# A change to a kernel

A Trainium2 kernel in raw Bass. Each change is traced through the code before it is run; then its result is given, and at the end why.

## The inputs

From the reference program:

~~~python
kernel_name = 'mk_gnn_ffn_d1_gnn_r8_7a2eb6'
~~~

The reference program's inputs, by name, type and shape:

~~~text
x: float32 [1250, 1024]
src: int32 [40000]
dst: int32 [40000]
L0_gnn_W_self0: float32 [1024, 1024]
L0_gnn_W_neigh0: float32 [1024, 1024]
L0_gnn_b0: float32 [1024]
L0_gnn_W_self1: float32 [1024, 1024]
L0_gnn_W_neigh1: float32 [1024, 1024]
L0_gnn_b1: float32 [1024]
L0_ffn_rw1: float32 [1024, 1024]
L0_ffn_rb1: float32 [1024]
L0_ffn_rw2: float32 [1024, 8]
L0_ffn_rb2: float32 [8]
L0_ffn_ew1: float32 [8, 1024, 256]
L0_ffn_eb1: float32 [8, 256]
L0_ffn_ew2: float32 [8, 256, 1024]
L0_ffn_eb2: float32 [8, 1024]
~~~

## The kernel

This version passes the check below. Parts that the changes do not touch are left out, as marked.

~~~python
from contextlib import ExitStack
import concourse.bass as bass
from concourse import mybir
F32 = mybir.dt.float32
F32R = mybir.dt.float32r
BF16 = mybir.dt.bfloat16
F16 = mybir.dt.float16
I32 = mybir.dt.int32
U16 = mybir.dt.uint16
ALU = mybir.AluOpType
ACT = mybir.ActivationFunctionType
AX = mybir.AxisListType
ds = bass.ds
N = 1250
D = 1024
P = 125
NT = N // P
KT = D // 128
E = 40000
NCH = E // P
G = 4
W = 25
NW = N // W
KW = NT * W
SPAN = 1024
# ... lines 26 to 31 stand in the diff
HID = 256
TOP = 2
M = 256
# ... lines 35 to 41 stand in the diff
    deepest = max(lag for lag, _ in stages)
    loops = (n - deepest - 1) // 2
    def plain(t):
        for lag, part in stages:
            if 0 <= t - lag < n:
# ... lines 47 to 49 left out
    with e.Fori(0, loops) as r:
# ... lines 51 to 58 left out
def build(nc, I, out):
    ctx = ExitStack()
    with ctx:
        prog = {k: [] for k in ("sync", "scalar", "vector", "gpsimd", "tensor")}
        def on(engine):
            return prog[engine].append
        def sem(name):
            return ctx.enter_context(nc.semaphore(name))
        top = nc.sbuf_base + (-nc.sbuf_base) % 32
        R_H, R_A, R_ACC, R_SLAB, R_WORK = (top + x for x in (0, 80000, 130016, 155040, 179616))
        R_CONST = R_WORK + 25344
        class Region:
            def __init__(self, at):
                self.at = at
            def __call__(self, name, shape, dt):
# ... lines 74 to 77 left out
                self.at += size + (-size) % 32
                return t
        C = Region(R_CONST)
        ident = C("ident", [128, 128], F32)
        ones = C("ones", [128, 128], F32)
        bias = C("bias", [128, 3, KT], F32)
        ones_r = C("ones_r", [P, 128], F32R)
        rw2 = C("rw2", [128, KT, NX], F32)
        mv = C("mv", [P, 2, 2], F32)
        stats = C("stats", [P, 2, 2, 6], F32)
        rstd = C("rstd", [P, 2, 4], F32)
# ... lines 89 to 94 stand in the diff
        adj = Region(R_A)("adj", [P, NT, N], F32R)
        adj_f = adj[:].bitcast(F32)
        S = Region(R_WORK)
        src_hot = S("src_hot", [P, 2, G, P], BF16)
        key_hot = S("key_hot", [P, 2, G, KW], BF16)
        seq_i = S("seq_i", [P, KW], I32)
        seq16 = S("seq16", [P, KW], F16)
        dcol = S("dcol", [P, NCH], F32)
        scol = S("scol", [P, NCH + G], F32)
        key = S("key", [P, NCH + G], F32)
# ... lines 105 to 107 left out
        junk = S("junk", [P, NCH], F32)
        src_now = S("src_now", [P, 2, G], F32)
        key_now = S("key_now", [P, 2, G], F32)
        counted = S("counted", [P, 2, KW], F32)
# ... lines 112 to 115 left out
        window = S("window", [P, FAST], F32)
# ... lines 117 to 119 left out
        col = S("col", [P, 16], F32)
        assert S.at <= R_CONST
        S = Region(R_ACC + 16384)
# ... lines 123 to 126 left out
        S = Region(R_CONST + 3072)
        tabj = S("tabj", [1, FAST], I32)
        tabc = S("tabc", [1, FAST], I32)
        L = Region(R_ACC)
        xn = L("xn", [P, 2, D], F32)
        xin = L("xin", [P, 2, D], F32)
        L = Region(R_SLAB)
        w_raw = L("w_raw", [128, 2, KT, 128], F32)
        w_hi = L("w_hi", [128, 2, KT, 128], F32R)
        w_lo = L("w_lo", [128, 2, KT, 128], F32R)
        L = Region(R_WORK)
        yT = L("yT", [128, N], F32)
        self_part = L("self_part", [128, N], F32)
        dinv_row = L("dinv_row", [128, N], F32)
        y_hi = L("y_hi", [P, NT, 128], F32R)
        y_lo = L("y_lo", [P, NT, 128], F32R)
        L = Region(R_ACC)
# ... lines 144 to 150 stand in the diff
        rb2b = S("rb2b", [P, NX], F32)
        eb1c = S("eb1c", [128, NX * HK], F32)
        ids_i = S("ids_i", [128, NS * SUB], I32)
        id_now = S("id_now", [128, 2, SUB], I32)
        slot_now = S("slot_now", [P, 2, TOP], I32)
# ... lines 156 to 159 left out
        S = Region(R_WORK)
        before = S("before", [P, P], F32)
# ... lines 162 to 174 left out
        first = S("first", [P, NX], F32)
# ... lines 176 to 181 left out
        S = Region(R_H)
# ... lines 183 to 194 left out
        gate_T = S("gate_T", [NX, N], F32)
        eb2 = S("eb2", [NX, D], F32)
        assert S.at <= R_WORK
        S = Region(R_WORK)
        o_rows = S("o_rows", [128, 2, SUB, D], F32)
        assert S.at <= R_CONST
        S = Region(R_H)
        pick = S("pick", [P, 2, TOP, D], F32)
        r_rows = S("r_rows", [P, 2, D], F32)
# ... lines 204 to 210 stand in the diff
        s_id = sem("s_id")
        s_rb2 = sem("s_rb2")
        s_ones = sem("s_ones")
        s_none = sem("s_none")
        s_small = [sem(f"s_small{i}") for i in range(6)]
        def wait_apart(e, sem, value):
            e.wait_ge(sem, value)
            e.sem_inc(s_none, 1)
        @on("gpsimd")
        def _(e):
            e.memset(ident[:], 0.0).then_inc(s_id, 1)
# ... lines 222 to 227 left out
        def _(e):
            e.dma_start(s_rows[:], I["src"].rearrange("(t p n) -> p t n", p=80, n=P)).then_inc(s_small[1], 16)
            for b, name in enumerate(("L0_gnn_b0", "L0_gnn_b1", "L0_ffn_rb1")):
                e.dma_start(bias[:, b, :], I[name].rearrange("(k p) -> p k", p=128),
                            allow_slow_non_contiguous=True).then_inc(s_small[3 + b], 16)
# ... lines 233 to 237 left out
        s_etp = sem("s_etp")
# ... lines 239 to 241 left out
        def _(e):
            e.dma_start(d_rows[:], I["dst"].rearrange("(t p n) -> p t n", p=80, n=P)).then_inc(s_small[0], 16)
            e.dma_start(d_seq[:], I["dst"].rearrange("(p n) -> p n", p=P)).then_inc(s_seq, 16)
            e.wait_ge(s_dn, 1)
            e.dma_start(d_next[0:P - 1, :], I["dst"][1:1 + (P - 1) * NCH].rearrange("(p n) -> p n", p=P - 1)).then_inc(s_next, 16)
            e.dma_start(d_next[P - 1:P, 0:NCH - 1], I["dst"][1 + (P - 1) * NCH:E].rearrange("(p n) -> p n", p=1)).then_inc(s_next, 16)
# ... lines 248 to 263 left out
        def _(e):
# ... lines 265 to 269 left out
            def link(ins):
                n[0] += 1
                ins.then_inc(s_tb, 1)
                e.wait_ge(s_tb, n[0])
# ... lines 274 to 302 left out
            e.wait_ge(s_etp, 4)
            link(e.tensor_copy(first_, ps[0:NW, 4, 0:1]))
            link(e.scalar_tensor_tensor(out=o, in0=first_, scalar=-float(G), in1=c0, op0=ALU.mult, op1=ALU.add))
            e.sem_inc(s_ecast, 1)
            e.wait_ge(s_etp, 5)
            link(e.tensor_copy(dd, ps[0:NW, 4, 8:9]))
            link(e.tensor_scalar(past[:], step_n[0:NW, :], first_, None, ALU.is_ge))
            link(e.tensor_scalar(past_d[:], past[:], dd, None, ALU.mult))
            e.sem_inc(s_ecast, 1)
            e.wait_ge(s_next, 32)
            e.wait_ge(s_seq, 16)
            link(e.tensor_tensor(junk[:], d_seq[:], d_next[:], ALU.is_gt))
            link(e.tensor_reduce(col[:, 8:9], junk[:], AX.X, ALU.add))
            e.sem_inc(s_ecast, 1)
# ... lines 317 to 327 stand in the diff
        @on("tensor")
        def _(e):
            e.wait_ge(s_id, 2)
            e.wait_ge(s_ones, 1)
            def turn(i, rows):
                e.wait_ge(s_ecast, i + 1)
                for t in range(4):
                    mm = e.transpose(ps[0:P, i, 80 * t:80 * t + 80], rows[:, t, :], ident[0:80, 0:80])
                mm.then_inc(s_etp, 1)
            turn(0, d_rowf)
            e.wait_ge(s_tb, 1)
            for bank, row in ((2, 0), (3, P - 1)):
                mm = e.matmul(ps[0:NW, bank, 0:NCH], ident[0:P, row:row + 1].to_broadcast([P, NW]), dcol[:],
                              start=True, stop=True)
            mm.then_inc(s_etp, 1)
# ... lines 343 to 354 left out
        def split_slab(e, u, loaded, value, done):
            wait_apart(e, loaded, value)
            e.tensor_copy(w_hi[:, u, :, :], w_raw[:, u, :, :]).then_inc(done, 1)
        def rest_slab(e, u, done, value):
            e.wait_ge(done, value)
            e.tensor_tensor(w_lo[:, u, :, :], w_raw[:, u, :, :], w_hi[:, u, :, :].bitcast(F32), ALU.subtract).then_inc(done, 1)
        def product(e, bank, u, wait, full):
            for c, (a, w) in enumerate(COLS):
                wait(c)
                passes = ((w_hi, h_hi), (w_hi, h_lo), (w_lo, h_hi))
                n = 0
                for k in range(KT):
                    for wt, ht in passes:
                        n += 1
                        mm = e.matmul(ps[:, bank + c, 0:w], wt[:, u, k, :], ht[:, k, a:a + w],
# ... lines 370 to 376 stand in the diff
            w_ok = [sem(f"{tag}_wok{u}") for u in range(2)]
            @on("sync")
            def _(e):
                loadable(e)
                for u, w in enumerate((w_neigh, w_self)):
                    e.dma_start(w_raw[:, u, :, :], view(w)[:, :, 0:128]).then_inc(w_in[u], 16)
# ... lines 383 to 394 stand in the diff
            x_in = [sem(f"{tag}_in{u}") for u in range(2)]
            st = sem(f"{tag}_st")
            sq = sem(f"{tag}_sq")
            xr = sem(f"{tag}_xr")
            tp = sem(f"{tag}_tp")
            hi = sem(f"{tag}_hi")
            lo = sem(f"{tag}_lo")
# ... lines 402 to 404 left out
            def _(e):
                free(e)
                e.sem_inc(xr, 2)
                def load(i, u):
                    e.dma_start(rows(i, u), src[ds(i * P, P), :]).then_inc(x_in[u], 16)
                def store(i, u):
                    e.wait_ge(xr, i + 3)
                    e.dma_start(t_out[ds(i * P, P), :], xn[:, u, :]).then_inc(t_st[u], 16)
# ... lines 413 to 477 left out
            def _(e):
# ... lines 479 to 481 left out
                def head(i, u, q):
                    e.wait_ge(xr, i + 3)
                    for g in range(2):
# ... lines 485 to 488 left out
                        mm.then_inc(tp, 1)
                pipeline(e, NT, (0, head))
            if kept is not None:
                @on("gpsimd")
                def _(e):
                    def add(i, u, q):
                        e.wait_ge(xr, i + 3)
                        e.tensor_tensor(rows(i, u), rows(i, u), xn[:, u, :], ALU.add).then_inc(sm, 1)
                    pipeline(e, NT, (0, add))
            return dict(lo=(lo, 2 * NT + 4), t_st=t_st, sm=(sm, NT + 2))
        ln0 = layer_norm("ln0", I["x"], lambda e: None)
        s_az = sem("s_az")
        s_acc = sem("s_acc")
# ... lines 502 to 589 stand in the diff
        def sums(e, ones_, adj_):
            for c, (a, w) in enumerate(COLS):
                for k in range(NT):
                    mm = e.matmul(ps[:, 3 + c, 0:w], ones_, adj_[:, k, a:a + w], start=(k == 0), stop=(k == NT - 1))
                mm.then_inc(s_deg, 1)
# ... lines 595 to 600 stand in the diff
            with e.If(big):
                sums(e, ones[0:P, :], adj_f)
            with e.Else():
                e.sem_inc(s_deg, 3)
        @on("vector")
# ... lines 606 to 624 stand in the diff
            agg_out = sem(f"{tag}_aggout")
            t_full = sem(f"{tag}_tfull")
            t_hi = sem(f"{tag}_thi")
            t_free = sem(f"{tag}_tfree")
            sp_free = sem(f"{tag}_spfree")
            u_done = sem(f"{tag}_udone")
# ... lines 631 to 637 stand in the diff
            def _(e):
                with e.Fori(1, KT) as m:
                    for u, w in enumerate((w_neigh, w_self)):
                        e.wait_ge(w_ok[u], 2 * m)
                        e.dma_start(w_raw[:, u, :, :], view(w)[:, :, ds(m * 128, 128)]).then_inc(w_in[u], 16)
            @on("gpsimd")
            def _(e):
                with e.Fori(1, KT) as m:
                    for u, full, n in ((0, x_full, 3 * m), (1, z_full, 6 * m - 3)):
                        e.wait_ge(full, n)
                        split_slab(e, u, w_in[u], 16 * m + 16, w_ok[u])
                        rest_slab(e, u, w_ok[u], 2 * m + 1)
# ... lines 650 to 656 stand in the diff
                def neigh(m):
                    e.wait_ge(w_ok[0], 2 * m + 2)
                    product(e, 0, 0, lambda c: e.wait_ge(x_free, 3 * m + c + 1), x_full)
                def own(m):
                    e.wait_ge(w_ok[1], 2 * m + 2)
                    product(e, 3, 1, lambda c: e.wait_ge(agg_out, 3 * m + c + 1), z_full)
                def turn(n0, source, partitions, width):
                    for g, (t, n) in enumerate(GROUPS):
                        e.wait_ge(t_free, n0 + g // 2)
                        for i in range(n):
# ... lines 667 to 717 stand in the diff
                        e.activation(yT[:, a:a + w], ps[:, c, 0:w], ACT.Copy).then_inc(x_free, 1)
                def own(m):
                    for c, (a, w) in enumerate(COLS):
                        e.wait_ge(z_full, 6 * m + c + 1)
                        wait_apart(e, sp_free, 3 * m + c + 1)
                        e.activation(self_part[:, a:a + w], ps[:, 3 + c, 0:w], ACT.Identity,
                                     bias=bias[:, b, ds(m, 1)]).then_inc(own_out, 1)
                def high(m):
                    for g, (t, n) in enumerate(GROUPS):
                        e.wait_ge(t_full, T * m + g + 1)
# ... lines 728 to 750 stand in the diff
                step(0, first=True)
# ... lines 752 to 759 stand in the diff
                def low(m):
                    for g, (t, n) in enumerate(GROUPS):
                        e.wait_ge(t_hi, 3 * m + g + 1)
# ... lines 763 to 770 stand in the diff
                        e.wait_ge(agg_out, 3 * m + c + 1 + 3)
                        e.tensor_tensor(layer_out[:, a:a + w], layer_out[:, a:a + w], self_part[:, a:a + w], ALU.add)\
                            .then_inc(u_done, 1)
                        e.wait_ge(u_done, 3 * m + c + 1)
                        e.sem_inc(sp_free, 1)
                def residual(m):
                    e.wait_ge(x_in, 16 * m + 16)
                    e.wait_ge(st, 16 * m + 16)
                    for g, (t, n) in enumerate(GROUPS):
                        e.wait_ge(t_full, T * m + 3 + g + 1)
                        e.tensor_tensor(x2_slab[:, t:t + n, :], ps[0:P, 6 + g % 2, 0:128 * n].rearrange("p (k n) -> p k n", k=n),
# ... lines 782 to 842 stand in the diff
        rw1_view = I["L0_ffn_rw1"].rearrange("(k p) n -> p k n", p=128)
        @on("sync")
        def _(e):
            e.dma_start(rw2[:], I["L0_ffn_rw2"].rearrange("(k p) n -> p k n", p=128)).then_inc(s_small[2], 16)
            for u in range(2):
                e.wait_ge(l1["w_ok"][u], 2 * KT)
                e.dma_start(w_raw[:, u, :, :], rw1_view[:, :, 128 * u:128 * u + 128]).then_inc(r_in[u], 16)
        @on("gpsimd")
        def _(e):
            e.wait_ge(l1["z_full"][0], 6 * (KT - 1) + 3)
            for u in range(2):
                split_slab(e, u, r_in[u], 16, r_ok)
                rest_slab(e, u, r_ok, 2 * u + 1)
        ln2 = layer_norm("ln2", x2_d, lambda e: e.wait_ge(l1["st"], 16 * KT + 16), t_d, x2_all)
# ... lines 857 to 862 left out
        def _(e):
            with e.Fori(1, KT // 2) as q:
                for u in range(2):
                    e.wait_ge(r_ok, 4 * q + 2 * u - 2)
                    e.dma_start(w_raw[:, u, :, :], rw1_view[:, :, ds(q * 256 + 128 * u, 128)]).then_inc(r_in[u], 16)
        @on("gpsimd")
        def _(e):
            with e.Fori(1, KT // 2) as q:
                for u in range(2):
                    e.wait_ge(r_full, 6 * q + 3 * u)
                    split_slab(e, u, r_in[u], 16 * q + 16, r_ok)
                    rest_slab(e, u, r_ok, 4 * q + 2 * u + 1)
# ... lines 875 to 908 left out
        def _(e):
            normed(e)
            e.memset(hidden[:, 0, :], 0.0).then_inc(r_zero, 1)
            e.wait_ge(r_log, KT + 2)
        b_st = sem("b_st")
        @on("sync")
        def _(e):
            e.wait_ge(*ln2["sm"])
            e.dma_start(r_d.rearrange("(t p) n -> p t n", p=P), x2_all[:]).then_inc(b_st, 16)
# ... lines 918 to 932 left out
        def _(e):
            e.dma_start(rb2b[:], I["L0_ffn_rb2"].partition_broadcast(P)).then_inc(s_rb2, 16)
            e.dma_start(eb1c[:], I["L0_ffn_eb1"].rearrange("e (k p) -> p (e k)", p=128),
                        allow_slow_non_contiguous=True).then_inc(g_eb, 16)
            e.wait_ge(r_full, 3 * KT + 3)
            e.dma_start(eb2[:], I["L0_ffn_eb2"]).then_inc(g_b2, 16)
# ... lines 939 to 954 left out
            def link(ins):
                n[0] += 1
                ins.then_inc(g_v, 1)
                e.wait_ge(g_v, n[0])
# ... lines 959 to 1139 left out
        bank = lambda g: ps[:, g % 2, :].rearrange("p (k n) -> p k n", k=2)
# ... lines 1141 to 1152 left out
            def rows(s, u, q, groups=range(4)):
                for g in groups:
                    e.wait_ge(m_tx, 4 * s + g + 1 + 8)
                    e.activation(group(xt_hi, u, g), bank(g), ACT.Copy).then_inc(m_xhi, 1)
# ... lines 1157 to 1184 left out
            def rows(s, u, q, groups=range(4)):
                for g in groups:
                    e.wait_ge(m_xhi, 4 * s + g + 1)
                    e.tensor_tensor(group(xt_lo, u, g), bank(g), group(xt_hi, u, g).bitcast(F32), ALU.subtract).then_inc(m_xlo, 1)
# ... lines 1189 to 1275 left out
                def _(e, parts=parts):
                    for part in parts:
                        part(e)
# ... lines 1279 to 1295 left out
~~~

## The check

Each version is built for the chip and then run in the instruction-level simulator with its race detector on. The run must end, and the outputs must be finite and agree with the reference within bounds. A version can fail by a data race, a semaphore race, a deadlock, NaN or inf, wrong values, a read of memory that it has not written, or a refusal by the build. The simulator fills memory that was never written with NaN and refuses most reads of bytes that still belong to an earlier tile.

## Change 1, to the kernel above

~~~diff
--- before.py
+++ after.py
@@ -26,6 +26,8 @@
 EXACT = 4096.0
 FAST = NCH // G + NW
 ROUNDS = NCH // G
+SLOTS = 2 * KT
+LEAD = 2
 GROUPS = ((0, 4), (4, 4), (8, 2))
 COLS = ((0, 418), (418, 416), (834, 416))
 NX = 8
@@ -35,7 +37,6 @@
 NS = (TOP * N + NX * (M - 1)) // M
 SUB = M // 128
 HK = HID // 128
-H_IN = 4
 EPS = 1e-5
 ROUND = 1.5 * 2.0 ** 23
 def pipeline(e, n, *stages):
@@ -89,6 +90,8 @@
         epst = C("epst", [128, 1], F32)
         logit = C("logit", [P, NT, NX], F32)
         flagi = C("flagi", [1, 8], I32)
+        deg_max = C("deg_max", [1, 8], F32)
+        assert C.at <= R_CONST + 3072
         H = Region(R_H)
         h_hi = H("h_hi", [128, KT, N], F32R)
         h_lo = H("h_lo", [128, KT, N], F32R)
@@ -144,7 +147,11 @@
         layer_out = L("layer_out", [128, N], F32)
         x_slab = L("x_slab", [P, NT, 128], F32)
         x2_slab = L("x2_slab", [P, NT, 128], F32)
-        h_in = Region(R_ACC + 5024)("h_in", [128, H_IN, N], F32)
+        L = Region(R_ACC)
+        yT0 = L("yT0", [128, N], F32)
+        self0 = L("self0", [128, N], F32)
+        y_hi0 = L("y_hi0", [P, NT, 128], F32R)
+        y_lo0 = L("y_lo0", [P, NT, 128], F32R)
         x2_all = Region(R_A)("x2_all", [P, NT, D], F32)
         hidden = Region(R_ACC + 8192)("hidden", [128, 2, N], F32)
         S = Region(R_CONST + 3072)
@@ -204,7 +211,8 @@
         y_rows = S("y_rows", [P, 2, D], F32)
         ps = ctx.enter_context(nc.psum_tensor("ps", [128, 8, 512], F32))
         o_d = nc.dram_tensor("o_d", (NS * M, D), F32, kind="Internal").ap()
-        h1_d = nc.dram_tensor("h1_d", (KT, 128, N), F32, kind="Internal").ap()
+        y_d = nc.dram_tensor("y_d", (KT, 2, P, NT, 128), F32, kind="Internal").ap()
+        self_d = nc.dram_tensor("self_d", (KT, 128, N), F32, kind="Internal").ap()
         x2_d = nc.dram_tensor("x2_d", (N, D), F32, kind="Internal").ap()
         t_d = nc.dram_tensor("t_d", (N, D), F32, kind="Internal").ap()
         r_d = nc.dram_tensor("r_d", (N, D), F32, kind="Internal").ap()
@@ -317,11 +325,13 @@
             e.wait_ge(s_etp, 6)
             link(e.tensor_scalar(window[:], ps[0:P, 5, 0:FAST], -float(SPAN), float(SPAN), ALU.mult, ALU.add))
             link(e.tensor_scalar(tabj[:], ps[0:1, 5, 0:FAST], 1.0, None, ALU.subtract))
+            e.wait_ge(s_etp, 7)
+            link(e.tensor_scalar(col[0:1, 14:15], ps[0:1, 4, 16:17], 0.0, None, ALU.is_gt))
+            link(e.tensor_copy(flagi[:, 0:1], col[0:1, 14:15]))
+            link(e.tensor_scalar(col[0:1, 13:14], col[0:1, 14:15], float(NCH), None, ALU.mult))
             link(e.scalar_tensor_tensor(out=junk[0:1, 0:FAST], in0=step_n[0:1, :], scalar=float(G),
                                         in1=ps[0:1, 5, 256:256 + FAST], op0=ALU.mult, op1=ALU.add))
-            link(e.tensor_scalar(tabc[:], junk[0:1, 0:FAST], float(NCH), None, ALU.min))
-            e.wait_ge(s_etp, 7)
-            link(e.tensor_scalar(flagi[:, 0:1], ps[0:1, 4, 16:17], 0.0, None, ALU.is_equal))
+            link(e.tensor_scalar(tabc[:], junk[0:1, 0:FAST], col[0:1, 13:14], float(NCH), ALU.max, ALU.min))
             link(e.memset(col[:, 9:10], 0.0))
             link(e.memset(col[:, 15:16], -float(SPAN)))
             e.tensor_copy(ones_r[:], ones[0:P, :]).then_inc(s_tab, 1)
@@ -370,7 +380,7 @@
                                       start=(n == 1), stop=(n == 3 * KT))
                 mm.then_inc(full, 1)
         view = lambda w: w.rearrange("(k p) n -> p k n", p=128)
-        def first_slabs(tag, w_self, w_neigh, loadable, splittable):
+        def first_slabs(tag, w_self, w_neigh, loadable, splittable, split=2):
             x_full = sem(f"{tag}_xfull")
             z_full = sem(f"{tag}_zfull")
             w_in = [sem(f"{tag}_win{u}") for u in range(2)]
@@ -383,12 +393,12 @@
             @on("gpsimd")
             def _(e):
                 splittable(e)
-                for u in range(2):
+                for u in range(split):
                     split_slab(e, u, w_in[u], 16, w_ok[u])
                     rest_slab(e, u, w_ok[u], 1)
             return w_self, w_neigh, x_full, z_full, w_in, w_ok
         nothing = lambda e: None
-        slabs0 = first_slabs("l0", I["L0_gnn_W_self0"], I["L0_gnn_W_neigh0"], nothing, nothing)
+        slabs0 = first_slabs("l0", I["L0_gnn_W_self0"], I["L0_gnn_W_neigh0"], nothing, nothing, 1)
         def layer_norm(tag, src, free, t_out=None, kept=None):
             rows = (lambda i, u: kept[:, ds(i, 1), :].rearrange("p a n -> p (a n)")) if kept is not None else \
                 (lambda i, u: xin[:, u, :])
@@ -502,88 +512,209 @@
         @on("gpsimd")
         def _(e):
             e.memset(adj_f, 0.0).then_inc(s_az, 1)
-        now = sem("now")
-        hot = sem("hot")
-        prod = sem("prod")
-        out_ = sem("out_")
-        took = sem("took")
-        moved = sem("moved")
         class Counts:
-            def scalar(e, n, u, c, base):
-                wait_apart(e, hot, n + 1)
+            def __init__(self, tag):
+                self.now = sem(f"{tag}_now")
+                self.hot = sem(f"{tag}_hot")
+                self.prod = sem(f"{tag}_prod")
+                self.out = sem(f"{tag}_out")
+                self.took = sem(f"{tag}_took")
+            def start(self, e):
+                e.sem_inc(self.hot, 2)
+                e.sem_inc(self.prod, 2)
+                e.sem_inc(self.out, 1)
+                e.sem_inc(self.took, 2)
+            def place(self, e, n, u, c, base):
+                wait_apart(e, self.hot, n + 1)
                 e.activation(src_now[:, u, :], scol[:, ds(c, G)], ACT.Copy)
-                e.activation(key_now[:, u, :], key[:, ds(c, G)], ACT.Identity, bias=base).then_inc(now, 1)
-            def evict(e, n, u):
-                e.wait_ge(took, n + 1)
-                wait_apart(e, prod, n + 3)
-                e.activation(counted[:, u, :], ps[0:P, u, 0:KW], ACT.Copy).then_inc(out_, 1)
-            def vector(e, n, u):
-                e.wait_ge(now, n + 1)
-                e.wait_ge(prod, n + 1)
+                e.activation(key_now[:, u, :], key[:, ds(c, G)], ACT.Identity, bias=base).then_inc(self.now, 1)
+            def evict(self, e, n, u):
+                e.wait_ge(self.took, n + 1)
+                wait_apart(e, self.prod, n + 3)
+                e.activation(counted[:, u, :], ps[0:P, 6, 0:KW], ACT.Copy).then_inc(self.out, 1)
+            def rows(self, e, n, u):
+                e.wait_ge(self.now, n + 1)
+                e.wait_ge(self.prod, n + 1)
                 for g in range(G):
                     e.tensor_scalar(src_hot[:, u, g, :], seq16[:, 0:P], src_now[:, u, g:g + 1], None, ALU.is_equal)
                 for g in range(G):
                     ins = e.tensor_scalar(key_hot[:, u, g, :], seq16[:], key_now[:, u, g:g + 1], None, ALU.is_equal)
-                ins.then_inc(hot, 1)
-            def tensor(e, n, u):
-                e.wait_ge(hot, n + 3)
-                e.wait_ge(out_, n + 1)
+                ins.then_inc(self.hot, 1)
+            def multiply(self, e, n, u):
+                e.wait_ge(self.hot, n + 3)
+                e.wait_ge(self.out, n + 1)
                 for g in range(G):
-                    mm = e.matmul(ps[0:P, u, 0:KW], src_hot[:, u, g, :], key_hot[:, u, g, :], start=(g == 0), stop=(g == G - 1))
-                mm.then_inc(prod, 1)
-            def gpsimd(e, n, u, j):
-                e.wait_ge(out_, n + 3)
-                wait_apart(e, took, n + 2)
+                    mm = e.matmul(ps[0:P, 6, 0:KW], src_hot[:, u, g, :], key_hot[:, u, g, :], start=(g == 0), stop=(g == G - 1))
+                mm.then_inc(self.prod, 1)
+            def add(self, e, n, u, j):
+                e.wait_ge(self.out, n + 2)
+                wait_apart(e, self.took, n + 2)
                 cols = adj_f[:, :, ds(j * W, W)]
-                e.tensor_tensor(cols, counted[:, u, :].rearrange("p (t w) -> p t w", t=NT), cols, ALU.add).then_inc(took, 1)
+                e.tensor_tensor(cols, counted[:, u, :].rearrange("p (t w) -> p t w", t=NT), cols, ALU.add).then_inc(self.took, 1)
         def window_of(e, s):
             return e.value_load(tabj[0:1, ds(s, 1)], min_val=0, max_val=NW - 1)
         def chunk_of(e, s):
             return e.value_load(tabc[0:1, ds(s, 1)], min_val=0, max_val=NCH)
-        def fast(engine, e):
-            pipeline(e, FAST, *dict(
-                scalar=((0, lambda s, u, q: Counts.scalar(e, s, u, chunk_of(e, s), window[:, ds(s, 1)])),
-                        (2, lambda s, u, q: Counts.evict(e, s, u))),
-                vector=((0, lambda s, u, q: Counts.vector(e, s, u)),),
-                tensor=((0, lambda s, u, q: Counts.tensor(e, s, u)),),
-                gpsimd=((0, lambda s, u, q: Counts.gpsimd(e, s, u, window_of(e, s))),))[engine])
-        def full(engine, e):
-            base = col[:, 9:10]
-            with e.Fori(0, NW) as j:
-                n = j * ROUNDS
-                pipeline(e, ROUNDS, *dict(
-                    scalar=((0, lambda s, u, q: Counts.scalar(e, n + s, u, s * G, base)),
-                            (2, lambda s, u, q: Counts.evict(e, n + s, u))),
-                    vector=((0, lambda s, u, q: Counts.vector(e, n + s, u)),),
-                    tensor=((0, lambda s, u, q: Counts.tensor(e, n + s, u)),),
-                    gpsimd=((0, lambda s, u, q: Counts.gpsimd(e, n + s, u, j)),))[engine])
-                if engine == "scalar":
-                    wait_apart(e, now, n + ROUNDS)
-                    e.activation(base, base, ACT.Identity, bias=col[:, 15:16]).then_inc(moved, 1)
-                    e.wait_ge(moved, j + 1)
-        def both(engine):
+        moved = sem("moved")
+        s_any = sem("s_any")
+        any_order, by_order = Counts("any"), Counts("sorted")
+        def unsorted(engine):
             @on(engine)
             def _(e):
                 e.wait_ge(s_tab, 1)
                 e.wait_ge(s_az, 1)
                 if engine == "tensor":
-                    e.sem_inc(hot, 2)
-                    e.sem_inc(prod, 2)
-                    e.sem_inc(out_, 2)
-                    e.sem_inc(took, 2)
+                    any_order.start(e)
+                    by_order.start(e)
+                base = col[:, 9:10]
                 flag = e.value_load(flagi[0:1, 0:1], min_val=0, max_val=1)
                 with e.If(flag):
-                    fast(engine, e)
+                    with e.Fori(0, NW) as j:
+                        n = j * ROUNDS
+                        pipeline(e, ROUNDS, *dict(
+                            scalar=((0, lambda s, u, q: any_order.place(e, n + s, u, s * G, base)),
+                                    (2, lambda s, u, q: any_order.evict(e, n + s, u))),
+                            vector=((0, lambda s, u, q: any_order.rows(e, n + s, u)),),
+                            tensor=((0, lambda s, u, q: any_order.multiply(e, n + s, u)),),
+                            gpsimd=((0, lambda s, u, q: any_order.add(e, n + s, u, j)),))[engine])
+                        if engine == "scalar":
+                            wait_apart(e, any_order.now, n + ROUNDS)
+                            e.activation(base, base, ACT.Identity, bias=col[:, 15:16]).then_inc(moved, 1)
+                            e.wait_ge(moved, j + 1)
                     if engine == "gpsimd":
-                        e.wait_ge(took, FAST + 2)
+                        e.wait_ge(any_order.took, NW * ROUNDS + 2)
                 with e.Else():
-                    full(engine, e)
-                    if engine == "gpsimd":
-                        e.wait_ge(took, NW * ROUNDS + 2)
+                    e.sem_inc(s_none, 1)
                 if engine == "gpsimd":
-                    e.sem_inc(s_acc, 1)
+                    e.sem_inc(s_any, 1)
         for engine in ("scalar", "vector", "gpsimd", "tensor"):
-            both(engine)
+            unsorted(engine)
+        assert FAST == SLOTS * KT + LEAD
+        _, _, x_full, z_full, w_in, w_ok = slabs0
+        x_free = sem("x_free")
+        own_out = sem("own_out")
+        t_full = sem("t_full")
+        t_hi = sem("t_hi")
+        t_free = sem("t_free")
+        y_st = sem("y_st")
+        TURNS = {9: 0, 12: 1, 15: 2}
+        def high_group(e, g, out):
+            t, n = GROUPS[g]
+            return out[:, t:t + n, :], ps[0:P, 7, 0:128 * n].rearrange("p (k n) -> p k n", k=n)
+        def tiles(e, body):
+            with e.Fori(0, KT - 1) as m:
+                body(m, False)
+            body(KT - 1, True)
+        @on("tensor")
+        def _(e):
+            e.wait_ge(*ln0["lo"])
+            e.sem_inc(x_free, 3)
+            e.sem_inc(own_out, 3)
+            e.sem_inc(z_full, 3)
+            e.sem_inc(t_free, 1)
+            def body(m, last):
+                for t in range(SLOTS):
+                    own, k = divmod(t, KT)
+                    if k == 0:
+                        e.wait_ge(w_ok[own], 2 * m + 2)
+                    for p, (wt, ht) in enumerate(((w_hi, h_hi), (w_hi, h_lo), (w_lo, h_hi))):
+                        for c, (a, w) in enumerate(COLS):
+                            if k == 0 and p == 0:
+                                e.wait_ge((x_free, own_out)[own], 3 * m + c + 1)
+                            mm = e.matmul(ps[:, 3 * own + c, 0:w], wt[:, own, k, :], ht[:, k, a:a + w],
+                                          start=(k == 0 and p == 0), stop=(k == KT - 1 and p == 2))
+                            if k == KT - 1 and p == 2:
+                                mm.then_inc((x_full, z_full)[own], 1)
+                    if t in TURNS:
+                        g = TURNS[t]
+                        e.wait_ge(x_free, 3 * m + 6)
+                        e.wait_ge(t_free, 3 * m + g + 1)
+                        i0, n = GROUPS[g]
+                        for i in range(n):
+                            mm = e.transpose(ps[0:P, 7, 128 * i:128 * i + 128], yT0[:, P * (i0 + i):P * (i0 + i + 1)], ident[:])
+                        mm.then_inc(t_full, 1)
+                    by_order.multiply(e, SLOTS * m + t, t % 2)
+            tiles(e, body)
+            for n in range(SLOTS * KT, FAST):
+                by_order.multiply(e, n, n % 2)
+        @on("scalar")
+        def _(e):
+            e.wait_ge(s_small[3], 16)
+            e.wait_ge(*ln0["lo"])
+            e.wait_ge(s_any, 1)
+            def place(s, u):
+                by_order.place(e, s, u, chunk_of(e, s), window[:, ds(s, 1)])
+            for s in range(LEAD):
+                place(s, s % 2)
+            def body(m, last):
+                for t in range(SLOTS):
+                    place(SLOTS * m + t + LEAD, t % 2)
+                    by_order.evict(e, SLOTS * m + t, t % 2)
+                    if t == KT - 1:
+                        for c, (a, w) in enumerate(COLS):
+                            e.wait_ge(x_full, 3 * m + c + 1)
+                            e.activation(yT0[:, a:a + w], ps[:, c, 0:w], ACT.Copy).then_inc(x_free, 1)
+                    if t in TURNS:
+                        if TURNS[t] == 0:
+                            e.wait_ge(y_st, 48 * m + 16)
+                        e.wait_ge(t_full, 3 * m + TURNS[t] + 1)
+                        to, bank = high_group(e, TURNS[t], y_hi0)
+                        e.activation(to, bank, ACT.Copy).then_inc(t_hi, 1)
+                    if t == SLOTS - 1:
+                        for c, (a, w) in enumerate(COLS):
+                            wait_apart(e, z_full, 3 * m + c + 1 + 3)
+                            e.activation(self0[:, a:a + w], ps[:, 3 + c, 0:w], ACT.Identity,
+                                         bias=bias[:, 0, ds(m, 1)]).then_inc(own_out, 1)
+            tiles(e, body)
+            for n in range(SLOTS * KT, FAST):
+                by_order.evict(e, n, n % 2)
+        @on("vector")
+        def _(e):
+            for s in range(LEAD):
+                by_order.rows(e, s, s % 2)
+            def body(m, last):
+                for t in range(SLOTS):
+                    by_order.rows(e, SLOTS * m + t + LEAD, t % 2)
+                    if t in TURNS:
+                        e.wait_ge(t_hi, 3 * m + TURNS[t] + 1)
+                        to, bank = high_group(e, TURNS[t], y_lo0)
+                        e.tensor_tensor(to, bank, high_group(e, TURNS[t], y_hi0)[0].bitcast(F32),
+                                        ALU.subtract).then_inc(t_free, 1)
+            tiles(e, body)
+        @on("gpsimd")
+        def _(e):
+            def body(m, last):
+                for t in range(SLOTS):
+                    s = SLOTS * m + t
+                    by_order.add(e, s, t % 2, window_of(e, s))
+                    if t == 1:
+                        e.wait_ge(z_full, 3 * m + 3)
+                        split_slab(e, 1, w_in[1], 16 * m + 16, w_ok[1])
+                    if t == 4:
+                        rest_slab(e, 1, w_ok[1], 2 * m + 1)
+                    if t == KT + 1 and not last:
+                        e.wait_ge(x_full, 3 * m + 3)
+                        split_slab(e, 0, w_in[0], 16 * m + 32, w_ok[0])
+                    if t == KT + 4 and not last:
+                        rest_slab(e, 0, w_ok[0], 2 * m + 3)
+            tiles(e, body)
+            for n in range(SLOTS * KT, FAST):
+                by_order.add(e, n, n % 2, window_of(e, n))
+            e.wait_ge(by_order.took, FAST + 2)
+            e.sem_inc(s_acc, 1)
+        @on("sync")
+        def _(e):
+            e.sem_inc(y_st, 16)
+            with e.Fori(1, KT) as m:
+                for u, w in enumerate((I["L0_gnn_W_neigh0"], I["L0_gnn_W_self0"])):
+                    e.wait_ge(w_ok[u], 2 * m)
+                    e.dma_start(w_raw[:, u, :, :], view(w)[:, :, ds(m * 128, 128)]).then_inc(w_in[u], 16)
+                e.wait_ge(t_free, 3 * m + 1)
+                for i, t in enumerate((y_hi0, y_lo0)):
+                    e.dma_start(y_d[ds(m - 1, 1), i].rearrange("a p t n -> p (a t) n"),
+                                t[:].bitcast(F32)).then_inc(y_st, 16)
+                e.wait_ge(own_out, 3 * m + 3)
+                e.dma_start(self_d[ds(m - 1, 1)].rearrange("a p n -> p (a n)"), self0[:]).then_inc(y_st, 16)
         s_deg = sem("s_deg")
         s_big = sem("s_big")
         s_drow = sem("s_drow")
@@ -595,6 +726,7 @@
         @on("tensor")
         def _(e):
             e.wait_ge(s_acc, 1)
+            e.wait_ge(own_out, 3 * KT + 3)
             sums(e, ones_r[:], adj)
             e.wait_ge(s_big, 6)
             big = e.value_load(flagi[0:1, 1:2], min_val=0, max_val=1)
@@ -606,19 +738,97 @@
         def _(e):
             for c, (a, w) in enumerate(COLS):
                 e.wait_ge(s_deg, c + 1)
-                e.tensor_reduce(col[0:1, 10 + c:11 + c], ps[0:1, 3 + c, 0:w], AX.X, ALU.max).then_inc(s_big, 1)
+                e.tensor_reduce(deg_max[:, c:c + 1], ps[0:1, 3 + c, 0:w], AX.X, ALU.max).then_inc(s_big, 1)
             e.wait_ge(s_big, 3)
-            e.tensor_reduce(col[0:1, 13:14], col[0:1, 10:13], AX.X, ALU.max).then_inc(s_big, 1)
+            e.tensor_reduce(deg_max[:, 3:4], deg_max[:, 0:3], AX.X, ALU.max).then_inc(s_big, 1)
             e.wait_ge(s_big, 4)
-            e.tensor_scalar(col[0:1, 14:15], col[0:1, 13:14], EXACT, None, ALU.is_ge).then_inc(s_big, 1)
+            e.tensor_scalar(deg_max[:, 4:5], deg_max[:, 3:4], EXACT, None, ALU.is_ge).then_inc(s_big, 1)
             e.wait_ge(s_big, 5)
-            e.tensor_copy(flagi[:, 1:2], col[0:1, 14:15]).then_inc(s_big, 1)
+            e.tensor_copy(flagi[:, 1:2], deg_max[:, 4:5]).then_inc(s_big, 1)
             e.wait_ge(s_deg, 6)
             for c, (a, w) in enumerate(COLS):
-                e.tensor_scalar(self_part[:, a:a + w], ps[:, 3 + c, 0:w], 1.0, None, ALU.max).then_inc(s_drow, 1)
+                e.tensor_scalar(yT[:, a:a + w], ps[:, 3 + c, 0:w], 1.0, None, ALU.max).then_inc(s_drow, 1)
                 e.wait_ge(s_drow, 2 * c + 1)
-                e.reciprocal(dinv_row[:, a:a + w], self_part[:, a:a + w]).then_inc(s_drow, 1)
-        def layer(tag, slabs, b, last, free, h_ready, own_ready, meanwhile=None):
+                e.reciprocal(dinv_row[:, a:a + w], yT[:, a:a + w]).then_inc(s_drow, 1)
+        z2_full = sem("z2_full")
+        part_done = sem("part_done")
+        u_done = sem("u_done")
+        h_h = sem("h_h")
+        h_l = sem("h_l")
+        y_in = [sem(f"y_in{u}") for u in range(2)]
+        held = ((y_hi0, y_lo0, self0), (y_hi, y_lo, self_part))
+        h_row = lambda t, k: t[:, ds(k, 1), :].rearrange("p a n -> p (a n)")
+        def aggregate(e, banks, parts, big, ready, full):
+            def sums(parts, adj_):
+                for c, (a, w) in enumerate(COLS):
+                    ready(c)
+                    n = 0
+                    for k in range(NT):
+                        for y in parts:
+                            n += 1
+                            mm = e.matmul(ps[:, banks + c, 0:w], y[:, k, :], adj_[:, k, a:a + w],
+                                          start=(n == 1), stop=(n == 2 * NT))
+                    mm.then_inc(full, 1)
+            with e.If(big):
+                sums([y[:].bitcast(F32) for y in parts], adj_f)
+            with e.Else():
+                sums(parts, adj)
+        @on("sync")
+        def _(e):
+            e.wait_ge(s_acc, 1)
+            e.wait_ge(y_st, 48 * (KT - 1) + 16)
+            e.sem_inc(u_done, 3)
+            def load(i, u, q):
+                e.wait_ge(u_done, 3 * i + 3)
+                for t, d in zip(held[1 - u], (y_d[ds(i, 1), 0], y_d[ds(i, 1), 1], self_d[ds(i, 1)])):
+                    if t.dtype == F32R:
+                        e.dma_start(t[:].bitcast(F32), d.rearrange("a p t n -> p (a t) n")).then_inc(y_in[1 - u], 16)
+                    else:
+                        e.dma_start(t[:], d.rearrange("a p n -> p (a n)")).then_inc(y_in[1 - u], 16)
+            pipeline(e, KT - 1, (0, load))
+        @on("tensor")
+        def _(e):
+            big = e.value_load(flagi[0:1, 1:2], min_val=0, max_val=1)
+            e.wait_ge(t_free, 3 * KT + 1)
+            aggregate(e, 0, held[0][:2], big, lambda c: None, z2_full)
+            e.wait_ge(s_drow, 6)
+            def item(i, u, q):
+                e.wait_ge(y_in[1 - u], 48 * q + 48)
+                aggregate(e, 3 - 3 * u, held[1 - u][:2], big, lambda c: e.wait_ge(u_done, 3 * i + c + 1), z2_full)
+            pipeline(e, KT - 1, (0, item))
+        @on("vector")
+        def _(e):
+            def total(n, k, banks, self_):
+                for c, (a, w) in enumerate(COLS):
+                    e.wait_ge(z2_full, 3 * n + c + 1)
+                    e.tensor_tensor(layer_out[:, a:a + w], ps[:, banks + c, 0:w], dinv_row[:, a:a + w], ALU.mult).then_inc(part_done, 1)
+                    e.wait_ge(part_done, 3 * n + c + 1)
+                    e.tensor_tensor(layer_out[:, a:a + w], layer_out[:, a:a + w], self_[:, a:a + w], ALU.add)\
+                        .then_inc(u_done, 1)
+                e.wait_ge(h_h, n + 1)
+                e.scalar_tensor_tensor(out=h_row(h_lo, k), in0=layer_out[:], scalar=0.0, in1=h_row(h_hi, k).bitcast(F32),
+                                       op0=ALU.max, op1=ALU.subtract).then_inc(h_l, 1)
+                e.wait_ge(h_l, n + 1)
+            total(0, KT - 1, 0, self0)
+            def item(i, u, q):
+                e.wait_ge(y_in[1 - u], 48 * q + 48)
+                total(i + 1, i, 3 - 3 * u, held[1 - u][2])
+            pipeline(e, KT - 1, (0, item))
+        @on("scalar")
+        def _(e):
+            def relu(n, k):
+                wait_apart(e, u_done, 3 * n + 6)
+                e.activation(h_row(h_hi, k), layer_out[:], ACT.Relu).then_inc(h_h, 1)
+            relu(0, KT - 1)
+            pipeline(e, KT - 1, (0, lambda i, u, q: relu(i + 1, i)))
+        def l0_products(e):
+            e.wait_ge(x_full, 3 * KT)
+            e.wait_ge(z_full, 3 * KT + 3)
+        def l0_split(e):
+            for u in range(2):
+                e.wait_ge(w_ok[u], 2 * KT)
+        slabs1 = first_slabs("l1", I["L0_gnn_W_self1"], I["L0_gnn_W_neigh1"], l0_split, l0_products)
+        def layer(tag, slabs, b, free):
             w_self, w_neigh, x_full, z_full, w_in, w_ok = slabs
             x_free = sem(f"{tag}_xfree")
             own_out = sem(f"{tag}_ownout")
@@ -631,7 +841,7 @@
             x_in = sem(f"{tag}_xin")
             st = sem(f"{tag}_st")
             x2_ok = sem(f"{tag}_x2ok")
-            T = 6 if last else 3
+            T = 6
             nat = lambda a: a.rearrange("(t p) n -> p t n", p=P)
             x_view, x2_view = nat(I["x"]), nat(x2_d)
             @on("sync")
@@ -650,7 +860,6 @@
             @on("tensor")
             def _(e):
                 free(e)
-                h_ready(e)
                 big = e.value_load(flagi[0:1, 1:2], min_val=0, max_val=1)
                 e.sem_inc(x_free, 3)
                 e.sem_inc(agg_out, 3)
@@ -667,51 +876,33 @@
                             mm = e.transpose(ps[0:P, 6 + g % 2, 128 * i:128 * i + 128],
                                              source[:, P * (t + i):P * (t + i + 1)], ident[:])
                         mm.then_inc(t_full, 1)
-                def sums(m, parts, adj_):
-                    for c, (a, w) in enumerate(COLS):
-                        e.wait_ge(own_out, 3 * m + c + 1)
-                        n = 0
-                        for k in range(NT):
-                            for y in parts:
-                                n += 1
-                                mm = e.matmul(ps[:, 3 + c, 0:w], y[:, k, :], adj_[:, k, a:a + w],
-                                              start=(n == 1), stop=(n == 2 * NT))
-                        mm.then_inc(z_full, 1)
-                def aggregate(m):
+                def aggregated(m):
                     e.wait_ge(t_free, T * m + 3)
-                    with e.If(big):
-                        sums(m, (y_hi[:].bitcast(F32), y_lo[:].bitcast(F32)), adj_f)
-                    with e.Else():
-                        sums(m, (y_hi, y_lo), adj)
+                    aggregate(e, 3, (y_hi, y_lo), big, lambda c: e.wait_ge(own_out, 3 * m + c + 1), z_full)
                 def back(m):
                     e.wait_ge(u_done, 3 * m + 3)
                     turn(T * m + 3, layer_out, 128, P)
                 def step(m, first=False, final=False):
-                    if first:
-                        own_ready(e)
                     own(m)
-                    if last and not first:
+                    if not first:
                         back(m - 1)
                     e.wait_ge(x_free, 3 * m + 6)
                     turn(T * m, yT, 128, P)
                     if not final:
                         neigh(m + 1)
-                    aggregate(m)
+                    aggregated(m)
                 neigh(0)
                 step(0, first=True)
                 with e.Fori(1, KT - 1) as m:
                     step(m)
                 step(KT - 1, final=True)
-                if last:
-                    back(KT - 1)
+                back(KT - 1)
             @on("scalar")
             def _(e):
                 e.wait_ge(s_small[3 + b], 16)
                 free(e)
-                own_ready(e)
                 e.sem_inc(sp_free, 3)
-                if last:
-                    e.sem_inc(st, 16)
+                e.sem_inc(st, 16)
                 def neigh(m):
                     for c, (a, w) in enumerate(COLS):
                         e.wait_ge(x_full, 3 * m + c + 1)
@@ -728,23 +919,16 @@
                         e.activation(y_hi[:, t:t + n, :], ps[0:P, 6 + g % 2, 0:128 * n].rearrange("p (k n) -> p k n", k=n),
                                      ACT.Copy).then_inc(t_hi, 1)
                 def store(m):
-                    if not last:
-                        e.wait_ge(u_done, 3 * m + 3)
-                        e.dma_start(h1_d[ds(m, 1), :, :].rearrange("a p n -> p (a n)"), layer_out[:]).then_inc(st, 16)
-                    else:
-                        e.wait_ge(x2_ok, 3 * m + 3)
-                        e.dma_start(x2_view[:, :, ds(m * 128, 128)], x2_slab[:]).then_inc(st, 16)
+                    e.wait_ge(x2_ok, 3 * m + 3)
+                    e.dma_start(x2_view[:, :, ds(m * 128, 128)], x2_slab[:]).then_inc(st, 16)
                 def fetch(m):
-                    if last:
-                        e.dma_start(x_slab[:], x_view[:, :, ds(m * 128, 128)]).then_inc(x_in, 16)
+                    e.dma_start(x_slab[:], x_view[:, :, ds(m * 128, 128)]).then_inc(x_in, 16)
                 def step(m, first=False, final=False):
                     own(m)
-                    if not last and not first:
-                        store(m - 1)
                     high(m)
                     if not final:
                         neigh(m + 1)
-                    if last and not first:
+                    if not first:
                         store(m - 1)
                     fetch(m)
                 neigh(0)
@@ -752,8 +936,7 @@
                 with e.Fori(1, KT - 1) as m:
                     step(m)
                 step(KT - 1, final=True)
-                if last:
-                    store(KT - 1)
+                store(KT - 1)
             @on("vector")
             def _(e):
                 free(e)
@@ -763,8 +946,6 @@
                         e.tensor_tensor(y_lo[:, t:t + n, :], ps[0:P, 6 + g % 2, 0:128 * n].rearrange("p (k n) -> p k n", k=n),
                                         y_hi[:, t:t + n, :].bitcast(F32), ALU.subtract).then_inc(t_free, 1)
                 def total(m):
-                    if not last:
-                        e.wait_ge(st, 16 * m)
                     for c, (a, w) in enumerate(COLS):
                         e.wait_ge(z_full, 6 * m + 3 + c + 1)
                         e.tensor_tensor(layer_out[:, a:a + w], ps[:, 3 + c, 0:w], dinv_row[:, a:a + w], ALU.mult).then_inc(agg_out, 1)
@@ -782,61 +963,19 @@
                                         x_slab[:, t:t + n, :], ALU.add).then_inc(x2_ok, 1)
                         e.wait_ge(x2_ok, 3 * m + g + 1)
                         e.sem_inc(t_free, 1)
-                def step(m, first=False, final=False):
-                    if last and not first:
+                def step(m, first=False):
+                    if not first:
                         residual(m - 1)
                     low(m)
-                    if final and meanwhile:
-                        meanwhile(e)
                     total(m)
                 step(0, first=True)
-                with e.Fori(1, KT - 1) as m:
+                with e.Fori(1, KT) as m:
                     step(m)
-                step(KT - 1, final=True)
-                if last:
-                    residual(KT - 1)
+                residual(KT - 1)
             return dict(st=st, z_full=(z_full, 6 * KT), w_ok=w_ok, u_done=u_done)
-        def turned(e):
-            e.wait_ge(ln0["lo"][0], ln0["lo"][1])
-            e.wait_ge(s_acc, 1)
-        h_got = [sem(f"h_got{u}") for u in range(H_IN)]
-        h_h = sem("h_h")
-        h_l = sem("h_l")
-        h_row = lambda t, k: t[:, ds(k, 1), :].rearrange("p a n -> p (a n)")
-        def relu_low(e, k, source):
-            e.wait_ge(h_h, k + 1)
-            e.scalar_tensor_tensor(out=h_row(h_lo, k), in0=source, scalar=0.0, in1=h_row(h_hi, k).bitcast(F32),
-                                   op0=ALU.max, op1=ALU.subtract).then_inc(h_l, 1)
-        l0 = layer("l0", slabs0, 0, False, turned, nothing, lambda e: e.wait_ge(s_drow, 6),
-                   lambda e: [relu_low(e, k, h_in[:, k % H_IN, :]) for k in range(KT - 1)])
-        def l0_products(e):
-            e.wait_ge(l0["z_full"][0], 6 * (KT - 1) + 3)
-        def l0_split(e):
-            for u in range(2):
-                e.wait_ge(l0["w_ok"][u], 2 * KT)
-        slabs1 = first_slabs("l1", I["L0_gnn_W_self1"], I["L0_gnn_W_neigh1"], l0_split, l0_products)
-        @on("sync")
-        def _(e):
-            for k in range(KT - 1):
-                e.wait_ge(l0["st"], 16 * k + 16)
-                if k >= H_IN:
-                    e.wait_ge(h_l, k - H_IN + 1)
-                e.dma_start(h_in[:, k % H_IN, :], h1_d[k]).then_inc(h_got[k % H_IN], 16)
-        @on("scalar")
-        def _(e):
-            l0_products(e)
-            for k in range(KT - 1):
-                e.wait_ge(h_got[k % H_IN], 16 * (k // H_IN) + 16)
-                e.activation(h_row(h_hi, k), h_in[:, k % H_IN, :], ACT.Relu).then_inc(h_h, 1)
-            e.wait_ge(l0["u_done"], 3 * KT)
-            e.activation(h_row(h_hi, KT - 1), layer_out[:], ACT.Relu).then_inc(h_h, 1)
-        @on("vector")
-        def _(e):
-            relu_low(e, KT - 1, layer_out[:])
         def relued(e):
             e.wait_ge(h_l, KT)
-        l1 = layer("l1", slabs1, 1, True, lambda e: (e.wait_ge(*l0["z_full"]), e.wait_ge(l0["st"], 16 * (KT - 1))),
-                   relued, nothing)
+        l1 = layer("l1", slabs1, 1, relued)
         r_in = [sem(f"r_in{u}") for u in range(2)]
         r_ok = sem("r_ok")
         r_full = sem("r_full")
~~~

### Trace

1. The diff in order.
 - Constants: `SLOTS`=16, `LEAD`=2; `H_IN` goes.
 - `deg_max` is added in the constant region, with an assert.
 - `yT0`, `self0`, `y_hi0`, `y_lo0` are laid at `R_ACC`; `h_in` goes.
 - `y_d` and `self_d` replace `h1_d`.
 - Table preamble: the flag now means unsorted, and `tabc` is forced to NCH when it is set.
 - `first_slabs` gains `split`.
 - `Counts` becomes a class with its own semaphores and one bank, 6.
 - Layer 0 products (banks 0–5) and transposes (bank 7) are interleaved with 128 of 130 count slots.
 - Degrees use `deg_max` and `yT`.
 - A new aggregation phase uses `z2_full`, `u_done`, `y_in`, `h_h`, `h_l`.
 - `layer` keeps only the last-layer form.

2. Space. Constants: ident, ones and ones_r 1536, bias 96, rw2 256, mv 32, stats 96, rstd 32, epst 32, logit 320, flagi 32, deg_max 32. The total is 2464, under the asserted 3072. `R_ACC` spans 25024 bytes: yT0 ends at 5024, self0 at 10048, y_hi0 at 15168, y_lo0 at 20288. It fits.

3. Do these bytes still belong to `xn`, `xin` or the table scratch at `R_ACC + 16384`? Tensor and scalar both run `e.wait_ge(*ln0["lo"])` before the loop. Vector writes y_lo0 only after `t_hi`, hence after scalar's wait. Vector consumed the scratch before `s_tab`. `layer_out` is yT0's bytes; its first write follows `z2_full`, which tensor raises after its last transpose. Closed.

4. Preamble. The wait for `s_etp` 7 moves above `tabc`. The printed vector lines between have no `s_ecast` increment, so tensor needs nothing from them. Column 14 is 1 when unsorted, column 13 is then 320, and `max` then `min` gives 320 exactly. Sorted gives max(junk, 0). `by_order` therefore adds only padding after the unsorted path. The first lines that form `ps` bank 5 are left out.

5. `Counts`, starting values hot 2, prod 2, out 1, took 2.
 - place(2) needs hot 3, which is rows(0).
 - rows(2) needs prod 3, which is multiply(0).
 - multiply(1) needs out 2, which is evict(0), so one bank is safe.
 - evict(2) needs took 3, which is add(0), so `counted[0]` is free.
 - add(n) needs out n+2, which is evict(n).
 - The end is took 132 = FAST+2, with FAST = 80+50 = 130 = 16*8+2.
 Scalar waits for `s_any` before the first `by_order` place, and everything else hangs on that chain. Closed.

6. Can the interleave deadlock? Take slot 9 of tile m. Tensor's turn needs x_free 3m+6, given by scalar in slot 7. Its multiply needs rows(9), issued by vector in slot 7, and evict(8). Scalar then places item 11 and evicts item 9, and only afterwards waits for `t_full`, already issued by tensor before multiply(9). Vector's rows(11) needs multiply(9), then `t_hi`. Slot 12's turn needs t_free 3m+2, from vector's slot 9. No cycle.

7. Slabs. `split=1` leaves w_ok[0]=2. Gpsimd slot 1 of tile 0 waits z_full 3 (the initial value) and w_in[1] 16, and slot 4 brings w_ok[1] to 2; tensor's slot 8 wants 2. Slot 9 waits x_full 3 and w_in[0] 32, and slot 12 brings w_ok[0] to 4, as tile 1 wants. Tile 7 leaves both at 16 = 2*KT. Sync in trip 1 waits w_ok 2 and 2, t_free 4 (1+3), own_out 6 (3+3). Every value arrives.

8. May y_hi0 be overwritten during its store? Scalar waits y_st 48m+16 at slot 9: tile 1 wants 64, the initial 16 plus three stores of tile 0. self0 is written later in the same body, and y_lo0 after `t_hi`. The last trip stores tile 6; tile 7 stays resident. Closed. yT0 of tile m+1 is written after scalar has itself seen all three `t_full` of tile m.

9. Degrees. Tensor waits own_out 27, so banks 3–5 are evacuated before `sums`. `col` lies in `R_WORK` where sync may load y_hi, y_lo and self_part after `s_acc`; the results moved to `deg_max`, which avoids those bytes. Scratch moved from self_part to yT, also disjoint from the loads.

10. Does total(0) read `dinv_row` too early on vector? The Trainium skill's VectorE page states that a same-engine read after write needs a semaphore. Tensor waits `s_drow` 6 only after aggregate 0, so `z2_full` does not prove it. Columns 0–833 are covered by the loop's own waits for s_drow 3 and 5. Columns 834–1249 are written by the last reciprocal; before total's c=2 read, vector waits part_done 1 and 2, raised by completed instructions queued behind that reciprocal. The PSUM page calls VectorE's queue strict FIFO, so this closes.

11. Aggregation slots. load(0) fills held[1] and y_in[1] to 48. load(1) overwrites held[0] after u_done 6, which is sync's 3 plus total(0)'s 3. Item 1 uses banks 0–2 after u_done 4, 5, 6, total(0)'s columns. load(6) wants 21, totals 0–5. relu(n) wants 3n+6, matching. total(n+1) overwrites layer_out after h_l n+1 and h_h n+1. Banks 3–5 for item 0 wait s_drow 6.

12. Is `u_done` a race, since sync adds 3 and vector adds singly? Sync's `e.sem_inc(u_done, 3)` waits on y_st, while vector's total(0) depends on tensor and not on sync, so those increments are unordered. Each wait is tested. Sync's wait for 3 follows its own increment. Tensor's waits for 1–3 come after y_in[1] 48, hence after that increment. Scalar's and sync's waits for 6 need all six: total(1) cannot start before h_h 1. No wait passes early on any order, yet a strict rule on unordered increments could object. This remains the weakest point.

13. Layer 1. `relued` waits h_l 8 on tensor, scalar and vector, covering all uses of held, layer_out and the banks. Gpsimd splits after x_full 24 and z_full 27. z_full still grows 6 per tile. The loop on vector to KT plus `residual(KT - 1)` equals the former sequence.

14. Forecast. Every buffer and bank reuse traced has a wait that covers it. The riskiest access is total(0)'s read of `dinv_row`, closed by the `part_done` waits; the riskiest semaphore is `u_done`, whose waits all need the intended increments. A pass is expected, with a semaphore race as the chief alternative.

Verdict before the run: it passes the check (chance of passing: 66 in 100).

### Result

The version passed the check.

## Why change 1 passed

A near version failed with a data race:

~~~text
RaceCondition: Single-core race (core 0)
WRITE(layer_out_103) without proper synchronization with prior op READ(layer_out_103) which is DVE instruction #1191, but this WRITE is only synchronized with DVE instructions through #1190.
Prior Instruction I-3396 : DVE TensorScalarPtr wait:S[h_h]>=1 out=[dt.float32r@h_lo_62_set+8750:[[10000, 128], [1, 1250]]] in=[dt.float32@layer_out_103_set:[[1250, 128], [1, 1250]], 0, dt.float32@h_hi_61_set+8750:[[10000, 128], [1, 1250]]] op0=AluOpType.max reverse0=False op1=AluOpType.subtract reverse1=False apply_transpose=False is_tensor_scalar_addr=False is_scalar_tensor_tensor=True is_tensor_tensor_scan=False negate_second_output=False  update:S[h_l]++1
[cut]
~~~

From that version to this one:

~~~diff
--- before.py
+++ after.py
@@ -557,4 +557,5 @@
             return e.value_load(tabc[0:1, ds(s, 1)], min_val=0, max_val=NCH)
         moved = sem("moved")
+        s_any = sem("s_any")
         any_order, by_order = Counts("any"), Counts("sorted")
         def unsorted(engine):
@@ -585,4 +586,6 @@
                 with e.Else():
                     e.sem_inc(s_none, 1)
+                if engine == "gpsimd":
+                    e.sem_inc(s_any, 1)
         for engine in ("scalar", "vector", "gpsimd", "tensor"):
             unsorted(engine)
@@ -639,4 +642,5 @@
             e.wait_ge(s_small[3], 16)
             e.wait_ge(*ln0["lo"])
+            e.wait_ge(s_any, 1)
             def place(s, u):
                 by_order.place(e, s, u, chunk_of(e, s), window[:, ds(s, 1)])
@@ -805,4 +809,5 @@
                 e.scalar_tensor_tensor(out=h_row(h_lo, k), in0=layer_out[:], scalar=0.0, in1=h_row(h_hi, k).bitcast(F32),
                                        op0=ALU.max, op1=ALU.subtract).then_inc(h_l, 1)
+                e.wait_ge(h_l, n + 1)
             total(0, KT - 1, 0, self0)
             def item(i, u, q):
~~~

The easiest place to break is vector's reuse of one `layer_out` for all eight totals. In `total(n, ...)` the last instruction, the `scalar_tensor_tensor` with `in0=layer_out[:]`, reads the whole row; the next total's first `tensor_tensor` writes the same columns. Both run on the Vector engine. The added `e.wait_ge(h_l, n + 1)` after that read orders them.

The near version lacked this wait. Its message names the read, I-3396, DVE instruction #1191, with output at `h_lo` +8750. Since 8750 = 7 * 1250, that is row 7, so `total(0, KT - 1, 0, self0)`. The later writer is cut from the message; likely it is the first multiply of `total(1, ...)`. The message says that write was synchronized only through #1190. That fits the other waits: `h_h` proves that scalar's `relu` ran, which had waited on `u_done`, so only the adds before the read were proven finished. Neither `z2_full` nor `y_in` follows the `h_l` increment for that total.

The deciding rule comes from the message: issue order on the Vector engine does not count for a write after a read. The Trainium skill's VectorE page measures stale same-engine reads after writes without a semaphore; it does not measure this opposite order, and no chip run is shown.

The trace in hindsight. One clause of step 12 is false as worded: `total(0)` does depend on sync, through its weight loads and through scalar's `e.wait_ge(y_st, 48 * m + 16)` in tile 7. It does not depend on sync's `u_done` increment, so those increments are still unordered. Step 11 decided it: "total(n+1) overwrites layer_out after h_l n+1 and h_h n+1" names the wait whose absence failed the near version, though briefly and without saying that `h_h` alone would leave the `h_lo` subtraction unproven. Step 14 ranked the `dinv_row` read as riskiest; the near run shows that the `layer_out` reuse was the one that broke. The result settles step 12's doubt for the checker: the unordered `u_done` increments by sync and vector were accepted. It also accepts step 10's inference that the `part_done` waits cover the last reciprocal. Step 3's claim about the table scratch, and part of step 4, rested on lines left out.

To carry over. When a change makes one engine reuse a single buffer on every trip, check that its own last reader is covered before the next trip's first write, by a wait (its own, or one that another engine made before the increment it waits for) or an explicit drain; a wait on another engine's reader proves, of the first engine's work, only what that other engine had waited for.
